# A change to a kernel

A Trainium2 kernel in raw Bass. Each change is traced through the code before it is run; then its result is given, and at the end why.

## The inputs

From the reference program:

~~~python
kernel_name = 'mk_flamingo_gated_d4_seqx_r8_c239d5'
~~~

The reference program's inputs, by name, type and shape:

~~~text
x: float32 [4, 256, 256]
ctx_1024: float32 [4, 256, 128]
fside_BxS2xS2_0: float32 [4, 256, 256]
g_xattn: float32 [4]
g_ffn: float32 [4]
L0_xattn_in_proj_w: float32 [256, 128]
L0_xattn_conv_w: float32 [256, 4]
L0_xattn_conv_b: float32 [256]
L0_xattn_x_proj_w: float32 [40, 256]
L0_xattn_dt_proj_w: float32 [256, 8]
L0_xattn_dt_proj_b: float32 [256]
L0_xattn_A_log: float32 [256, 16]
L0_xattn_D: float32 [256]
L0_ffn_Wr: float32 [8, 256]
L0_ffn_Wg: float32 [8, 176, 256]
L0_ffn_Wu: float32 [8, 176, 256]
L0_ffn_Wd: float32 [8, 256, 176]
L0_ffn_Wsg: float32 [352, 256]
L0_ffn_Wsu: float32 [352, 256]
L0_ffn_Wsd: float32 [256, 352]
L1_ffn_W_up: float32 [1024, 256]
L1_ffn_W_gate: float32 [1024, 256]
L1_ffn_W_down: float32 [256, 1024]
L2_xattn_Wq: float32 [256, 2048]
L2_xattn_Wk: float32 [128, 2048]
L2_xattn_Wv: float32 [128, 2048]
L2_xattn_Wo: float32 [2048, 256]
L2_xattn_gq: float32 [128]
L2_xattn_gk: float32 [128]
L2_ffn_w_gate: float32 [1024, 256]
L2_ffn_w_up: float32 [1024, 256]
L2_ffn_w_down: float32 [256, 1024]
L2_ffn_ln_weight: float32 [1024]
L3_xattn_Wq: float32 [128, 128]
L3_xattn_bq: float32 [128]
L3_xattn_Wk: float32 [128, 128]
L3_xattn_bk: float32 [128]
L3_ffn_w_gate_up: float32 [2048, 256]
L3_ffn_w_proj: float32 [256, 1024]
~~~

## The kernel

This version passes the check below. Parts that the changes do not touch are left out, as marked.

~~~python
from contextlib import ExitStack
import numpy as np
import concourse.bass as bass
from concourse import mybir
F32 = mybir.dt.float32
F32R = mybir.dt.float32r
BF16 = mybir.dt.bfloat16
U32 = mybir.dt.uint32
ALU = mybir.AluOpType
ACT = mybir.ActivationFunctionType
AXX = mybir.AxisListType.X
P = 128
B, S, D = 4, 256, 256
C = 128
NST = 16
DTR = 8
NE, FE, FS = 8, 176, 352
FR = NE * FE
FA = FR + FS
NC1 = (FA + P - 1) // P
NCR = FR // P
F = 1024
NCF = F // P
NH = 16
# ... lines 25 to 37 left out
    def sig(self, key, *label):
        s = self.sem(key)
        seen, n = self.seen[key], self.place[key]
        if label in seen:
            n %= len(seen)
            assert seen[n] == label, (key, label)
        else:
            assert n == len(seen), (key, label)
            seen.append(label)
        self.place[key] = n + 1
        return s, 1
    def at(self, b, key, *label):
        s = self.sem(key)
        if self.known is None:
            return s, 0
        n = self.known[key].index(label) + 1
        if b is None:
            return s, n
        b, ahead = b if isinstance(b, tuple) else (b, 0)
        return s, b * len(self.known[key]) + (ahead * len(self.known[key]) + n)
# ... lines 58 to 60 left out
def interleave(*stages):
    place = {s: next(s) for s in stages}
    while place:
        s = min(place, key=lambda s: place[s])
        at0 = place.pop(s)
        for new in s:
            assert new >= at0
            place[s] = new
            break
def build(nc, a, out, known=None):
    ctx = ExitStack()
    with ctx:
        o = Order(nc, ctx, known)
        sig, at = o.sig, o.at
# ... lines 75 to 85 left out
        identb = sb("identb", [P, P], BF16)
# ... lines 87 to 89 left out
        early = sb("early", [P, FR])
        esel = early[0:72, 0:FR // 2].bitcast(BF16)
        x4, e0 = cut(early, 0, 2, D)
        hT4, e0 = cut(early, e0, 2, S)
        cxT4, e0 = cut(early, e0, S)
        ln_ahead4 = []
        for dims in ((2, 6), (2, 2), (2,), (2,)):
            buf, e0 = cut(early, e0, *dims)
            ln_ahead4.append(buf)
        iota8 = sb("iota8", [P, NE])
# ... lines 100 to 109 left out
        wr = sb("wr", [P, 2, NE])
        first = sb("first", [P, 2 * FA * 2 + NC1 * D])
        wg1, e0 = cut(first, 0, 2, FA)
        wu1, e0 = cut(first, e0, 2, FA)
        wd1, e0 = cut(first, e0, NC1, D)
        wq4, e0 = cut(first, 0, 2, NH * P)
        wk4, e0 = cut(first, e0, NH, P)
        lnw, e0 = cut(first, e0, F)
        kT_tail, e0 = cut(first, e0, 6, S)
        pm_extra, e0 = cut(first, e0, 2, S)
        dg_extra, e0 = cut(first, e0, 2, P)
# ... lines 121 to 139 left out
        fw, e0 = cut(fside, 0, 2, D)
        fwT, e0 = cut(fside, e0, 2, D)
# ... lines 142 to 151 left out
        ssm_u, e0 = cut(sarena, 0, 3, 512)
        sdu, e0 = cut(sarena, e0, 2, S)
        sy, e0 = cut(sarena, e0, 2, S)
        ssm_da = sb("ssm_da", [P, 2, 2, S])
        m4f = m4[:, :, :].rearrange("p a b -> p (a b)")
        sdl, e0 = cut(m4f, 0, 2, S)
        su, e0 = cut(m4f, e0, 2, S)
        zs, e0 = cut(m4f, e0, 2, D)
        cxT0, e0 = cut(m4f, e0, S)
        s_a, e0 = cut(m4f, e0, 2 * S)
        s_b, e0 = cut(m4f, e0, 2 * S)
        s_c, e0 = cut(m4f, e0, 2 * S)
        lnst0, e0 = cut(m4f, e0, 2, 6)
        lnmv0, e0 = cut(m4f, e0, 2, 2)
        lnv0, e0 = cut(m4f, e0, 2)
        lnr0, e0 = cut(m4f, e0, 2)
# ... lines 168 to 181 left out
        lg = sb("lg", [P, 2, NE])
# ... lines 183 to 185 left out
        w1a = sb("w1a", [P, 2, NE])
        w1b = sb("w1b", [P, 2, NE])
# ... lines 188 to 190 left out
        dg2, e0 = cut(arena, 0, 4, P)
        xs2, e0 = cut(arena, e0, 4, D)
        rr2, e0 = cut(arena, e0, 4, D)
        hh2, e0 = cut(arena, e0, 2, D)
        a2a, e0 = cut(arena, e0, 2, P)
        a2, e0 = cut(arena, e0, 2, P)
# ... lines 197 to 203 left out
        qT, e0 = cut(pool0, 0, NH, S)
        kT_head, e0 = cut(pool0, e0, 10, S)
# ... lines 206 to 275 left out
        AT0 = {"in": 1, "ln": 1, "conv": 3, "gate": 3, "silu": 7, "proj": 9, "dt": 11, "plus": 13, "delta": 16}
# ... lines 277 to 299 left out
            def phase_a(b, last):
                one = slice(B - 1, B) if last else bass.ds(b, 1)
                for dst, src in ((cx[:, :, :], "cx"), (cxT[:, :], "cxT"), (fw, "fw"), (fwT, "fwT")):
                    sp.dma_start(flat(dst), a[src][one, :, :].rearrange("o p f -> p (o f)")).then_inc(dma_sem("loadA"), 16)
                if not last:
                    sp.wait_ge(*at(b, "sx.dve", "x", 1))
                    load_ahead(bass.ds(b + 1, 1))
                else:
                    sp.wait_ge(*at(b, "sx.dve", "yg"))
                    for n, src in enumerate(STAGED7):
                        if n:
                            sp.wait_ge(*at(None, "prep.act", "wb", n - 1))
                        sp.dma_start(stage7, a[src]).then_inc(dma_sem("staged7"), 16)
                    sp.wait_ge(*at(None, "prep.act", "wb", 2))
                    sp.wait_ge(*at(b, "s1.pe", "dn", NC1 - 1))
                    sp.dma_start(wq4, a["wq4"].rearrange("p (a b) -> p a b", a=2)).then_inc(dma_sem("w4"), 16)
                    sp.dma_start(wk4, a["wk4"].rearrange("p (a b) -> p a b", a=NH)).then_inc(dma_sem("w4"), 16)
                    sp.dma_start(lnw, a["lnw"]).then_inc(dma_sem("w4"), 16)
                    load_x4(slice(0, 1))
                    sp.wait_ge(*at(b, "s2.dve", "x", 1))
                    load_cx(slice(0, 1))
                    sp.dma_start(wvT, a["wvT"]).then_inc(dma_sem("wvo"), 16)
                    sp.dma_start(wo, a["wo"]).then_inc(dma_sem("wvo"), 16)
                sp.wait_ge(*at(b, "s3.dve", "x", 1))
                sp.dma_start(out[one, :, :].rearrange("o p f -> p (o f)"), flat(xo[:, :, :])).then_inc(dma_sem("storeA"), 16)
                sp.wait_ge(dma_sem("storeA"), b * 16 + 16)
                sp.sem_inc(pace)
            with sp.Fori(0, B - 1) as b:
                phase_a(b, False)
            phase_a(B - 1, True)
            def phase_b(b, last):
                one = slice(B - 1, B) if last else bass.ds(b, 1)
                for dst, src in ((x[:, :, :], out), (cxT[:, :], a["cxT"])):
                    sp.dma_start(flat(dst), src[one, :, :].rearrange("o p f -> p (o f)")).then_inc(dma_sem("loadB"), 16)
                if not last:
                    sp.wait_ge(*at(b, "s4.pe", "kq", NH - 1))
                    load_x4(bass.ds(b + 1, 1))
                    sp.wait_ge(*at(b, "sa.pe", "o", NH - 1))
                    load_cx(bass.ds(b + 1, 1))
                sp.wait_ge(*at(b, "s7.dve", "x", 1))
                sp.dma_start(out[one, :, :].rearrange("o p f -> p (o f)"), flat(xo[:, :, :])).then_inc(dma_sem("storeB"), 16)
                sp.wait_ge(dma_sem("storeB"), b * 16 + 16)
                sp.sem_inc(pace)
            with sp.Fori(0, B - 1) as b:
                phase_b(b, False)
            phase_b(B - 1, True)
            sp.wait_ge(dma_sem("storeB"), 16 * B)
        @block.gpsimd
        def _(pool):
            g = nc.gpsimd
            K = "prep.pool"
            g.memset(mhalf[:, :], -0.5).then_inc(*sig(K, "mh"))
            g.memset(ident[:, :], 0.0).then_inc(*sig(K, "z"))
            g.memset(sel[:, :, :], 0.0).then_inc(*sig(K, "z2"))
            g.memset(ones[:, :], 1.0).then_inc(*sig(K, "ones"))
            g.memset(early[:, :], 0.0).then_inc(*sig(K, "z30"))
            g.memset(w3[:, :, :], 0.0).then_inc(*sig(K, "z31"))
            g.memset(blockmean[:, :], 1.0 / 64).then_inc(*sig(K, "z4"))
            g.memset(phalf[:, :], 0.5).then_inc(*sig(K, "ph"))
            g.memset(eps5[:, :], 1e-5).then_inc(*sig(K, "e5"))
            g.memset(hot[:, :], 0.0).then_inc(*sig(K, "hot0"))
            pool.wait_ge(*at(None, K, "hot0"))
            for i in range(3):
                g.memset(hot[:, 15 + 32 * i:16 + 32 * i], 1.0).then_inc(*sig(K, "hot", i))
            g.memset(xpad[:, :, 0:3], 0.0).then_inc(*sig(K, "xpad"))
            g.memset(ssm_da[:, :, :, 0:1], 0.0).then_inc(*sig(K, "da0"))
            pool.wait_ge(*at(None, K, "da0"))
            g.affine_select(out=ident[:, :], in_=ident[:, :], compare_op=ALU.not_equal, fill=1.0, base=0,
                            pattern=[[-1, P]], channel_multiplier=1).then_inc(*sig(K, "ident"))
            for i in range(3):
                g.affine_select(out=sel[:, :, :], in_=sel[:, :, :], compare_op=ALU.not_equal, fill=1.0,
                                base=-32 * i, pattern=[[-1, NST], [0, P]], channel_multiplier=1
                                ).then_inc(*sig(K, "sel", i))
                pool.wait_ge(*at(None, K, "sel", i))
            lo, hi = blockmean[:, 0:64], blockmean[:, 64:P]
            g.affine_select(out=lo, in_=lo, compare_op=ALU.is_ge, fill=0.0, base=63, pattern=[[0, 64]],
                            channel_multiplier=-1).then_inc(*sig(K, "b0"))
            g.affine_select(out=hi, in_=hi, compare_op=ALU.is_ge, fill=0.0, base=-64, pattern=[[0, 64]],
                            channel_multiplier=1).then_inc(*sig(K, "b1"))
            g.iota(iota8[:, :], [[1, NE]], base=0, channel_multiplier=0,
# ... lines 380 to 396 stand in the diff
                g.tensor_tensor(lnr, lnv, mhalf[:, 0:2], ALU.pow).then_inc(*sig(f"{k}.pool", "lnr"))
            def s0(b):
                yield AT0["ln"]
                ln(b, "s0")
                yield AT0["plus"]
                pool.wait_ge(*at(b, "s0.act", "e1"))
                pool.wait_ge(*at(b, "s0.dve", "g"))
                pool.sem_inc(pace)
                g.tensor_scalar(s_wm, s_e1, 1.0, None, ALU.add).then_inc(*sig("s0.pool", "wm"))
                pool.wait_ge(*at(b, "s0.pool", "wm"))
                pool.wait_ge(*at(b, "s0.dve", "lo"))
                pool.sem_inc(pace)
                g.tensor_scalar(s_w1, s_wm, 1.0, None, ALU.subtract).then_inc(*sig("s0.pool", "w1"))
                yield AT0["plus"] + 1
                pool.wait_ge(*at(b, "s0.pool", "w1"))
                g.tensor_tensor(s_w1, s_e1, s_w1, ALU.subtract).then_inc(*sig("s0.pool", "lost"))
                yield AT0["delta"]
                pool.sem_inc(pace)
                for e in range(2):
                    g.tensor_scalar(sy[:, e, :], su[:, e, :], evec[:, e, 6:7], None, ALU.mult).then_inc(*sig("s0.pool", "yd", e))
                pool.wait_ge(*at(b, "s0.pool", "yd", 1))
                for n in range(NST):
                    yield at_state(n) + 1
                    pool.wait_ge(*at(b, "s0.dve", "hc", n))
                    if n:
                        pool.wait_ge(*at(b, "s0.pool", "y", n - 1))
                    g.tensor_tensor(sy, sy, ssm_u[:, n % 3, :].rearrange("p (e t) -> p e t", e=2), ALU.add).then_inc(*sig("s0.pool", "y", n))
            def s1(b):
                yield AT1["ln"]
                ln(b, "s1")
                for p, c in enumerate(ORDER1):
                    if c < NCR:
                        yield at_chunk(p) + 1
                        pool.wait_ge(*at(b, "s1.dve", "t2", p))
                        pool.wait_ge(*at(b, "r1.act", "wbe", c // 2))
                        if p >= 3:
                            pool.wait_ge(*at(b, "s1.pe", "dn", p - 3))
                        g.tensor_tensor(ac[p % 3][:, :], quarter(t2, p), wb[:, c, :], ALU.mult).then_inc(*sig("s1.pool", "act", p))
            def s2(b):
                yield AT2(0, 0)
                ln(b, "s2")
                for i in range(2):
                    n = 2 - i
                    yield AT2(i, 3)
                    pool.wait_ge(*at(b, "s2.dve", "ratio", i))
                    g.tensor_tensor(v2[:, i, 4:4 + n], v2[:, i, 2:2 + n], phalf[:, 0:n], ALU.pow).then_inc(*sig("s2.pool", "s", i))
            def swiglu(b, k):
                yield AT7["ln"]
                ln(b, k)
                for c in range(NCF):
                    yield at7(c) + 2
                    pool.wait_ge(*at(b, f"{k}.act", "hi", c))
                    if c >= 3:
                        pool.wait_ge(*at(b, f"{k}.pe", "dn", c - 3))
                    g.tensor_tensor(acl[c % 3][:, :], quarter(t2, c), ach[c % 3][:, :].bitcast(F32), ALU.subtract).then_inc(*sig(f"{k}.pool", "lo", c))
                    if k == "s7":
                        pool.wait_ge(*at(b, "s7.act", "sq", c))
                        if c:
                            pool.wait_ge(*at(b, "s7.pool", "ss", c - 1))
                            g.tensor_tensor(ss7[:, :], ss7[:, :], sq4[c % 2], ALU.add).then_inc(*sig("s7.pool", "ss", c))
                        else:
                            pool.sem_inc(pace)
                            g.tensor_copy(ss7[:, :], sq4[0]).then_inc(*sig("s7.pool", "ss", c))
                if k == "s7":
                    yield AT7["end"]
                    pool.wait_ge(*at(b, "s7.dve", "ms"))
                    g.tensor_tensor(s7v[:, 2:4], s7v[:, 0:2], mhalf[:, 0:2], ALU.pow).then_inc(*sig("s7.pool", "r"))
            def s4(b):
                yield AT4["ln"]
                ln(b, "s4")
            def s5(b):
                yield AT5["ln"]
                ln(b, "s5")
                for t in range(2):
                    for f in range(4):
                        c = 4 * t + f
                        yield at5h(c) + 2.6
                        pool.wait_ge(*at(b, "s5.act", "sq", c))
                        part = hs5[t][:, f * S:f * S + S]
                        g.tensor_tensor(part, part, lnw[:, f * S:f * S + S], ALU.mult).then_inc(*sig("s5.pool", "v", c))
                        if f == 0 and t:
                            yield AT5["tail0"] + 1
                            rsqrt5(b, 0)
                yield AT5["tail1"] + 1
                rsqrt5(b, 1)
            def rsqrt5(b, t):
                pool.wait_ge(*at(b, "s5.dve", "ms", t))
                g.tensor_tensor(v5[:, 20 + t:21 + t], v5[:, 18 + t:19 + t], mhalf[:, 0:1], ALU.pow).then_inc(*sig("s5.pool", "r", t))
            def s6(b):
                yield AT6["ln"]
                ln(b, "s6")
            def front(b):
                yield from s1(b)
                yield from s2(b)
                yield from later(swiglu(b, "s3"), A3)
# ... lines 492 to 498 stand in the diff
            pool.wait_ge(dma_sem("w4"), 48)
            def phase_b(b, ahead):
                interleave(rest(b), *([s4((b, 1))] if ahead else []))
                pool.wait_ge(*at(b, "s7.dve", "x", 1))
            def rest(b):
                yield from s5(b)
                yield from s6(b)
                yield from swiglu(b, "s7")
            interleave(s4(0))
            with pool.Fori(0, B - 1) as b:
                phase_b(b, True)
            phase_b(B - 1, False)
        @block.scalar
        def _(act):
            s = nc.scalar
            K = "prep.act"
            act.wait_ge(dma_sem("w0"), NW0)
            s.activation(tg[:, :], gates[:, :], ACT.Tanh).then_inc(*sig(K, "tg"))
            s.activation(nega[:, :, :], evec[:, :, 7:23], ACT.Exp).then_inc(*sig(K, "a"))
            act.wait_ge(*at(None, K, "a"))
            s.activation(nega[:, :, :], nega[:, :, :], ACT.Copy, scale=-1.0).then_inc(*sig(K, "nega"))
            s.activation(tgh[:, :], tg[:, :], ACT.Copy, scale=0.5).then_inc(*sig(K, "tgh"))
            s.activation(hcw[:, :, :], evec[:, :, 0:5], ACT.Copy, scale=0.5).then_inc(*sig(K, "hcw"))
            def ternary():
                for n in range(6):
                    yield at_ternary(n)
                    act.wait_ge(dma_sem(f"staged{n % 2}"), 16 * (n // 2 + 1))
                    if n:
                        act.wait_ge(*at(None, K, "abs", n - 1))
                    s.activation(q7b[2][:, :], stage_slot[n % 2], ACT.Abs, accum_out=wsum[:, n:n + 1]).then_inc(*sig(K, "abs", n))
            def group_ternary():
                for n in range(3):
                    yield at_group(n, -2)
                    act.wait_ge(dma_sem("staged7"), 16 * (n + 1))
                    s.activation(q7b[n][:, :], stage7, ACT.Copy).then_inc(*sig(K, "wb", n))
                    yield at_group(n, -1)
                    act.wait_ge(*at(None, K, "wb", n))
                    if n:
                        act.wait_ge(*at(None, "prep.dve", "q7", n - 1))
                    s.activation(tmpb[0], q7b[n][:, :], ACT.Abs).then_inc(*sig(K, "ab", n))
                    yield at_group(n, 0)
                    s.activation(tmpb[1], q7b[n][:, :], ACT.Sign).then_inc(*sig(K, "sgn", n))
            def evac_hT(b, k, dst=hT[:, :, :], bank=TR):
                act.wait_ge(*at(b, f"{k}.pe", "hT"))
                s.activation(dst, halves(bank), ACT.Copy).then_inc(*sig(f"{k}.act", "hT"))
            def s0(b):
                yield AT0["in"]
                act.wait_ge(*at(b, "s0.pe", "in"))
                s.activation(xpad[:, :, 3:], halves(BC0), ACT.Copy).then_inc(*sig("s0.act", "xpad"))
                yield AT0["gate"]
                act.wait_ge(*at(b, "s0.dve", "h", 1))
                s.activation(zth, zs, ACT.Tanh, scale=0.5).then_inc(*sig("s0.act", "zt"))
                yield AT0["silu"]
                act.wait_ge(*at(b, "s0.dve", "conv"))
                s.activation(sth, hconv, ACT.Tanh).then_inc(*sig("s0.act", "th"))
                yield AT0["proj"]
                act.wait_ge(*at(b, "s0.pe", "dtl"))
                s.activation(dtlo[:, :], BC1[0:DTR, 0:S], ACT.Copy).then_inc(*sig("s0.act", "dtlo"))
                s.activation(bchi[:, :], SX[0:96, :], ACT.Copy).then_inc(*sig("s0.act", "hi"))
                yield AT0["dt"]
                act.wait_ge(*at(b, "s0.pe", "dt"))
                for e in range(2):
                    s.activation(s_e1[:, e * S:e * S + S], BC0[:, e * S:e * S + S], ACT.Abs, bias=evec[:, e, 5:6]).then_inc(*sig("s0.act", "abs", e))
                act.wait_ge(*at(b, "s0.act", "abs", 1))
                s.activation(s_e1, s_e1, ACT.Exp, scale=-1.0).then_inc(*sig("s0.act", "e1"))
                yield AT0["plus"] + 1
                act.wait_ge(*at(b, "s0.pool", "w1"))
                s.activation(s_wm, s_wm, ACT.Ln).then_inc(*sig("s0.act", "l"))
                yield AT0["delta"]
                act.wait_ge(*at(b, "s0.dve", "dl"))
                for n in range(NST):
                    yield at_state(n - 1)
                    if n >= 2:
                        act.wait_ge(*at(b, "s0.dve", "scan", n - 2))
                    for e in range(2):
                        i = s.activation(ssm_da[:, n % 2, e, 1:], sdl[:, e, 1:], ACT.Exp, scale=nega[:, e, n:n + 1])
                    i.then_inc(*sig("s0.act", "da", n))
            def gelu_th(b, k, c, bank, scale):
                act.wait_ge(*at(b, f"{k}.pe", "gu", c))
                if c >= 4:
# ... lines 579 to 707 left out
            def phase_a(b, ahead):
                interleave(routing(b), front(b), s0((b, 1)) if ahead else group_ternary())
                act.wait_ge(*at(b, "s3.dve", "x", 1))
            interleave(s0(0), ternary())
# ... lines 712 to 719 left out
            def phase_b(b, ahead):
                attention(b)
                interleave(rest(b), *([s4((b, 1))] if ahead else []))
# ... lines 723 to 727 left out
            interleave(s4(0))
# ... lines 729 to 732 left out
        def _(pe):
# ... lines 734 to 737 left out
            pe.wait_ge(*at(None, "prep.pool", "identb"))
# ... lines 739 to 767 left out
            def s0(b):
                yield AT0["in"]
                ahead = b[0] * 32 + 64 if isinstance(b, tuple) else 32
                pe.wait_ge(dma_sem("loadS"), ahead)
                for e in range(2):
                    i = mm(BC0[:, e * S:e * S + S], inw[:, e * P:e * P + P], cxT0)
                i.then_inc(*sig("s0.pe", "in"))
                yield AT0["proj"]
                pe.wait_ge(*at(b, "s0.dve", "u"))
                for e in range(2):
                    i = mm(BC1[0:DTR, 0:S], xdt[:, e, :], su[:, e, :], start=e == 0, stop=e == 1)
                for j in range(2):
                    for e in range(2):
                        i = mm(SX[0:96, j * S:j * S + S], xw[:, e, j, :], su[:, e, :], start=e == 0, stop=e == 1)
                i.then_inc(*sig("s0.pe", "dtl"))
                yield AT0["dt"]
                pe.wait_ge(*at(b, "s0.act", "dtlo"))
                for e in range(2):
                    i = mm(BC0[:, e * S:e * S + S], dtw[:, e * P:e * P + P], dtlo[:, :])
                i.then_inc(*sig("s0.pe", "dt"))
                yield AT0["delta"]
                pe.wait_ge(*at(b, "s0.dve", "bc3"))
                for n in range(NST):
                    yield at_state(n - 1)
                    if n >= 2:
                        pe.wait_ge(*at(b, "s0.dve", "hc", n - 2))
                    elif n == 0:
                        pe.wait_ge(*at(b, "s0.act", "abs", 1))
                        pe.wait_ge(*at(b, "s0.dve", "mx", 1))
                    mm(BC[n % 2][:, :], sel[:, n, :], bc3[:, :]).then_inc(*sig("s0.pe", "bc", n))
# ... lines 798 to 803 left out
            def routing(b):
                yield AT1["lg"]
                pe.wait_ge(*at(b, "s1.act", "hT"))
                for t in range(2):
                    for d in range(2):
                        i = mm(TR[:, t * NE:t * NE + NE], hT[:, d, t * P:t * P + P], wr[:, d, :], start=d == 0, stop=d == 1)
# ... lines 810 to 812 left out
                for t in range(2):
                    i = t_.transpose(TRb[0:72, t * P:t * P + P], w3[:, t, :], identb[:, :])
                i.then_inc(*sig("r1.pe", "wT"))
                for j in range(NCR // 2 + 1):
                    yield at_wb(j)
                    pe.wait_ge(*(at(b, "r1.act", "wbe", j - 1) if j else at(b, "r1.act", "wT")))
                    for c in range(2 * j, min(2 * j + 2, NCR)):
                        i = mm(TR[:, c % 2 * S:c % 2 * S + S], esel[:, c * P:c * P + P], w3T[:, :])
# ... lines 821 to 849 left out
            def s2(b):
                yield AT2(0, 2)
                transpose_h(b, "s2")
                for i2 in range(2):
# ... lines 854 to 862 left out
                    for j in range(4):
                        for d in range(n):
                            col = j // 2 * n * S + d * S + j % 2 * P
                            i = t_.transpose(TRb[:, col:col + P], xq2[:, j, d * P:d * P + P], identb[:, :])
# ... lines 867 to 974 left out
            def s5(b):
                yield AT5["qT"]
                pe.wait_ge(*at(b, "s5.dve", "hq"))
                for t in range(2):
                    for d in range(2):
                        i = t_.transpose(TRb[:, d * S + t * P:d * S + t * P + P], hq5[:, t, d * P:d * P + P], identb[:, :])
# ... lines 981 to 983 left out
                def down5(t):
                    pe.wait_ge(*at(b, "s5.dve", "vq", t))
                    bank = (OB if t == 0 else MA)[:, :].bitcast(BF16)
                    for c in range(NCF):
                        i = t_.transpose(bank[:, c * P:c * P + P], vq5[:, t, c * P:c * P + P], identb[:, :])
# ... lines 989 to 1029 left out
            def phase_a(b, ahead):
                finish(b)
                interleave(routing(b), front(b), s0((b, 1)) if ahead else group_ternary())
                pe.wait_ge(*at(b, "s3.dve", "x", 1))
            interleave(s0(0), ternary())
# ... lines 1035 to 1047 left out
            def phase_b(b, ahead):
                attention(b)
                interleave(rest(b), *([s4((b, 1))] if ahead else []))
# ... lines 1051 to 1055 left out
            interleave(s4(0))
# ... lines 1057 to 1060 left out
        def _(dve):
# ... lines 1062 to 1143 left out
            def s0(b):
                K = "s0.dve"
                yield AT0["ln"]
                dve.wait_ge(dma_sem("loadS"), b[0] * 32 + 64 if isinstance(b, tuple) else 32)
                ln_stats(b, "s0", xin)
                yield AT0["ln"] + 1
                ln_apply(b, "s0", xin, zs)
                yield AT0["conv"]
# ... lines 1152 to 1155 left out
                for j in range(1, 4):
                    yield AT0["conv"] + j
# ... lines 1158 to 1162 left out
                yield AT0["silu"]
# ... lines 1164 to 1167 left out
                yield AT0["dt"]
# ... lines 1169 to 1176 left out
                yield AT0["plus"]
# ... lines 1178 to 1182 left out
                yield AT0["plus"] + 1
# ... lines 1184 to 1186 left out
                yield AT0["delta"]
# ... lines 1188 to 1231 left out
            def routing(b):
# ... lines 1233 to 1235 left out
                v.tensor_copy(lg[:, :, :], TR[:, 0:2 * NE].rearrange("p (t e) -> p t e", t=2)).then_inc(*sig(K, "lg"))
# ... lines 1237 to 1265 left out
                v.tensor_copy(w3[:, :, 0:NE], w1b[:, :, :]).then_inc(*sig(K, "whi"))
                dve.wait_ge(*at(b, K, "whi"))
                v.tensor_tensor(w1a[:, :, :], w1b[:, :, :], w3[:, :, 0:NE], ALU.subtract).then_inc(*sig(K, "wrest"))
                dve.wait_ge(*at(b, K, "wrest"))
                v.tensor_copy(w3[:, :, 32:32 + NE], w1a[:, :, :]).then_inc(*sig(K, "wmid"))
                dve.wait_ge(*at(b, K, "wmid"))
                v.tensor_tensor(w3[:, :, 64:64 + NE], w1a[:, :, :], w3[:, :, 32:32 + NE], ALU.subtract).then_inc(*sig(K, "w"))
# ... lines 1273 to 1520 left out
            def phase_a(b, ahead):
                finish(b)
                interleave(routing(b), front(b), s0((b, 1)) if ahead else group_ternary())
            interleave(s0(0), ternary())
# ... lines 1525 to 1527 left out
            def phase_b(b, ahead):
                attention(b)
                interleave(rest(b), *([s4((b, 1))] if ahead else []))
# ... lines 1531 to 1534 left out
            interleave(s4(0))
# ... lines 1536 to 1541 left out
def kernel(**inputs):
# ... lines 1543 to 1550 left out
    wd = np.concatenate([i["L0_ffn_Wd"].transpose(0, 2, 1).reshape(FR, D), i["L0_ffn_Wsd"].T,
                         np.zeros((NC1 * P - FA, D), xp.dtype)])
    tokens = lambda t: t.reshape(B, 2, P, -1).transpose(0, 2, 1, 3).reshape(B, P, -1)
    arrays = {
# ... lines 1555 to 1565 left out
        "wg1": chunks(np.concatenate([i["L0_ffn_Wg"].reshape(FR, D), i["L0_ffn_Wsg"]]).T, 2),
        "wu1": chunks(np.concatenate([i["L0_ffn_Wu"].reshape(FR, D), i["L0_ffn_Wsu"]]).T, 2),
# ... lines 1568 to 1596 left out
~~~

## The check

Each version is built for the chip and then run in the instruction-level simulator with its race detector on. The run must end, and the outputs must be finite and agree with the reference within bounds. A version can fail by a data race, a semaphore race, a deadlock, NaN or inf, wrong values, a read of memory that it has not written, or a refusal by the build. The simulator fills memory that was never written with NaN and refuses most reads of bytes that still belong to an earlier tile. The race detector takes semaphore waits and drains, with what follows from them, as order. Queue order serves between TensorE's matmuls and transposes, except in the row-tile case below; on another engine it does not order a compute instruction's write after an earlier compute instruction's read, whatever the distance. It also counts as data races, when nothing orders them, two engines on one PSUM bank and 32-partition quadrant, reads included; two matmuls from different row tiles of one tiling mode into one bank and quadrant; and two Pool instructions in which different Q7 cores both read or both write the same 16 partitions, the cores being counted from each operand's start partition. A wait on an engine's compute instruction covers its earlier compute instructions. Most reads of SBUF or PSUM bytes last written under another tensor's name are refused, padding included.

## Change 1, to the kernel above

~~~diff
--- before.py
+++ after.py
@@ -380,17 +380,19 @@
                    allow_small_or_imprecise_dtypes=True).then_inc(*sig(K, "iota"))
             pool.wait_ge(*at(None, K, "iota"))
             g.tensor_copy(identb[:, :], ident[:, :]).then_inc(*sig(K, "identb"))
-            pool.wait_ge(*at(None, K, "identb"))
-            for i in range(3):
-                rows = esel[32 * i:32 * i + NE, :]
-                g.memset(rows, 1.0).then_inc(*sig(K, "e0", i))
-                pool.wait_ge(*at(None, K, "e0", i))
-                g.affine_select(out=rows, in_=rows, compare_op=ALU.is_ge, fill=0.0, base=0,
-                                pattern=[[1, FR]], channel_multiplier=-FE).then_inc(*sig(K, "e1", i))
-                pool.wait_ge(*at(None, K, "e1", i))
-                g.affine_select(out=rows, in_=rows, compare_op=ALU.is_ge, fill=0.0, base=FE - 1,
-                                pattern=[[-1, FR]], channel_multiplier=FE).then_inc(*sig(K, "esel", i))
-                pool.wait_ge(*at(None, K, "esel", i))
+            def routes():
+                for i in range(3):
+                    yield AT0["delta"] + 0.1 * i
+                    pool.wait_ge(*at(0, "s0.pool", "yd", 1))
+                    rows = esel[32 * i:32 * i + NE, :]
+                    g.memset(rows, 1.0).then_inc(*sig(K, "e0", i))
+                    pool.wait_ge(*at(None, K, "e0", i))
+                    g.affine_select(out=rows, in_=rows, compare_op=ALU.is_ge, fill=0.0, base=0,
+                                    pattern=[[1, FR]], channel_multiplier=-FE).then_inc(*sig(K, "e1", i))
+                    pool.wait_ge(*at(None, K, "e1", i))
+                    g.affine_select(out=rows, in_=rows, compare_op=ALU.is_ge, fill=0.0, base=FE - 1,
+                                    pattern=[[-1, FR]], channel_multiplier=FE).then_inc(*sig(K, "esel", i))
+                    pool.wait_ge(*at(None, K, "esel", i))
             def ln(b, k):
                 _, _, lnv, lnr = ln_bufs(k)
                 pool.wait_ge(*at(b, f"{k}.dve", "lnv"))
@@ -492,7 +494,7 @@
             def phase_a(b, ahead):
                 interleave(front(b), *([s0((b, 1))] if ahead else []))
                 pool.wait_ge(*at(b, "s3.dve", "x", 1))
-            interleave(s0(0))
+            interleave(s0(0), routes())
             with pool.Fori(0, B - 1) as b:
                 phase_a(b, True)
             phase_a(B - 1, False)
~~~

### Trace

1. The diff, hunk by hunk.
 - Hunk 1 drops `pool.wait_ge(*at(None, K, "identb"))`. It moves the three-pass construction of `esel` (rows 0:8, 32:40 and 64:72 of `early[0:72, 0:704]` seen as BF16, 1408 columns) into a generator `routes()`. The semaphore is still `prep.pool`, with labels `e0`, `e1`, `esel` for i = 0..2. Each pass yields `AT0["delta"] + 0.1 * i` and gains `pool.wait_ge(*at(0, "s0.pool", "yd", 1))`.
 - Hunk 2 turns `interleave(s0(0))` into `interleave(s0(0), routes())`. No buffer, bank or shape changes.

2. Operands of the moved instructions. The memset and both `affine_select` calls are unchanged: SBUF only, 8 partitions from 0, 32 or 64, BF16. The fill of a pass is followed by a wait on `e0`, the first select by a wait on `e1`, the second by a wait on `esel`. Rows 0:8 sit on Q7 core 0, 32:40 on core 2 and 64:72 on core 4. The operations within a pass therefore stay ordered by semaphore, as the Trainium skill's GPSIMD page requires for anything that could cross cores. This place closes.

3. Does the fill of `rows` still come after `g.memset(early[:, :], 0.0)` (label `z30`)? Pool waits for `hot0`, later for `da0`, both issued after `z30`, and a wait on an engine's compute instruction covers its earlier compute instructions. It closes.

4. The removed `identb` wait. What followed it was the `esel` memset, which touches neither `ident` nor `identb`. PE has its own `pe.wait_ge(*at(None, "prep.pool", "identb"))`. Nothing on Pool in the printed lines reads `identb`. The label order in `prep.pool` stays `iota`, `identb`, `e0 0`, `e1 0`, `esel 0`, `e0 1` and so on, since `routes()` emits them in the same sequence, so PE's count for `identb` is the same number as before. It closes.

5. Who reads `esel`, and is the reader still behind it? PE reads it in `routing`: `mm(TR..., esel[:, c * P:c * P + P], w3T[:, :])`. If `interleave(s0(0), routes())` runs to its end, Pool has waited for `esel` 2 before it issues `lnr` of `s1`. DVE's normalisation, the `s1` transpose and `s1.act` `hT` hang on that, and `routing` begins with `pe.wait_ge(*at(b, "s1.act", "hT"))`. The chain would hold provided the Pool queue gets that far.

6. Does it get that far? The new wait names an instruction that Pool itself issues in `s0`: `g.tensor_scalar(sy[:, e, :], ...).then_inc(*sig("s0.pool", "yd", e))`. Pool processes its stream in order, so the wait must stand after that instruction in the emitted stream. The order is set by `interleave`, which is worked by hand next.

7. Start: `place = {s: next(s) for s in stages}`. `s0(0)` first yields `AT0["ln"]` = 1. `routes()` first yields 16 + 0.1 * 0 = 16.0. The dict is {s0: 1, routes: 16.0}, in that order.
 - Trip 1: min is s0. `place.pop(s)` removes it, `ln(b, "s0")` is emitted, and it yields `AT0["plus"]` = 13. `place[s] = new` inserts it again, at the end: {routes: 16.0, s0: 13}.
 - Trip 2: min is s0 (13). It emits `wm` and `w1`, yields 14, and is inserted at the end again.
 - Trip 3: min is s0 (14). It emits `lost`, and yields `AT0["delta"]` = 16: {routes: 16.0, s0: 16}.
 - Trip 4: the keys are 16.0 and 16, equal in Python. `min` returns the first smallest item in iteration order, and a popped and reinserted key iterates last. The first is `routes`.

8. Could the tie go to s0 because it is listed first in the call? Only if its dict position survived, and `place.pop(s)` followed by `place[s] = new` moves it to the end. By trip 4 it has been moved three times and `routes` never. So `routes` resumes first.

9. What is emitted on trip 4: `pool.wait_ge(*at(0, "s0.pool", "yd", 1))`. In the build with `known`, `at` computes n = index + 1. The labels of `s0.pool` in signalling order are `lnr`, `wm`, `w1`, `lost`, `yd 0`, `yd 1`, so n = 6, and with b = 0 the threshold is 0 * len + 6 = 6. The recording build returns 0 for every threshold, so it does not object. `sig` is untroubled as well, because the labels of each key still appear in one order.

10. What increments `s0.pool` before that point: `lnr`, `wm`, `w1`, `lost`, four increments of 1, so the value is at most 4. The two missing increments are the `yd` operations, emitted on trip 5 or later, behind the wait on the same Pool queue. No other engine's printed line signals `s0.pool`; the key belongs to Pool. The semaphore stays at 4 and the wait for 6 is never met.

11. Does the first pass of `routes` come before `yd` on every schedule? The order is fixed when the program is emitted and no timing alters it. After trip 4 `routes` yields 16.1, so s0 (16) would go next; passes i = 1 and 2 would wait legitimately. Only pass 0 stands ahead of the instruction it waits for, and one such wait is enough.

12. Consequence for the others. `s0.pool` `y` never signals and `esel` never completes. DVE and PE, waiting in turn on Pool's work for `s1`, stop too. No race appears ahead of this from the moved lines: before the stalled wait Pool issues exactly its former `s0` operations up to `lost`, only without the `esel` block in front.

13. Weighing. The operands, the label order, the dropped `identb` wait and the reader's chain all close. The self-wait in step 10 is certain on every schedule: Pool needs `s0.pool` at 6 while its own queue holds increments 5 and 6 behind the wait. The forecast is that the run stops with Pool blocked for ever, a deadlock.

Verdict before the run: it deadlocks (chance of passing: 3 in 100).

### Result

The version deadlocked.

~~~text
DeadlockException: Deadlock detected!
simulate(): machine quiescent with 29 timeline(s) still parked — deadlock:
  core 0 I-1049: parked on SemWait { wait: SyncWait { sync_type: semaphore, id: 125, ant_name: Some("s0_dve"), wait_mode: sem_ge_imm, wait_value: Some(38), wait_reg: None }, receive_overhead_ns: 8 }
  core 0 I-2579: parked on SemWait { wait: SyncWait { sync_type: semaphore, id: 125, ant_name: Some("s0_dve"), wait_mode: sem_ge_imm, wait_value: Some(37), wait_reg: None }, receive_overhead_ns: 29 }
[cut]
~~~

## Trying a fix

Steps 7 to 10 found it: `routes` wins the tie at 16, so Pool waits for `s0.pool` at 6 with only 4 signalled. The cut message shows `s0_dve` waits for 38 and 37, likely downstream. Pass 0 needs a later place than `AT0["delta"]`.

~~~diff
--- before.py
+++ after.py
@@ -383,5 +383,5 @@
             def routes():
                 for i in range(3):
-                    yield AT0["delta"] + 0.1 * i
+                    yield AT0["delta"] + 0.1 * (i + 1)
                     pool.wait_ge(*at(0, "s0.pool", "yd", 1))
                     rows = esel[32 * i:32 * i + NE, :]
~~~

At 16, `s0` is now the sole minimum, so both `yd` instructions are emitted before `routes` resumes at 16.1. The wait for 6 then names earlier Pool work, and it also orders `e0` after `identb`, so the dropped wait opens no semaphore race. Label order and counts stay. The remaining risk is a left-out line that waits for `esel` early or uses `early` during `s0`; the trace gives no sign of one. Chance of passing: 88 in 100.

The patched version passed the check.

The run confirms that with `routes` first placed at 16.1 the wait for 6 is met and no second fault shows; the patched version was not run on a chip. The patch cures the fault by emission order and adds no wait. It gives up no part of the change. That the `s0_dve` waits are downstream was a guess at left-out DVE lines, which the pass fits but does not show. No other printed place needs mending.

## Why change 1 failed

The deciding rule is in the code: `interleave` takes the smallest place, and Python's `min` keeps the first of equals, so of two generators at one place the one reinserted last loses the tie; here `s0` had been reinserted and `routes` never. Before the change the `esel` block stood ahead of all of `s0` and waited only for `prep.pool` labels already issued. The Trainium skill's TensorE page gives GPSIMD's queue as strict FIFO, and its hang page lists unsatisfiable semaphore waits as a cause. A chip would hang as well (not run).

The trace in hindsight. The forecast was right, by the true cause. Steps 7 to 10 decided it, and all recount correctly.

Step 2 is false in "32:40 on core 2 and 64:72 on core 4". Cores count from the operand's start partition, so each 8-row operand lies on core 0. The waits between the operations stand regardless.

Step 12 is misplaced in "waiting in turn on Pool's work for `s1`". The visible waits are on `s0_dve`, so the stall likely already lies in `s0`, where Pool's `y` is missing; the DVE lines that would show it are left out.

The patched version supports steps 3 to 5: the `identb` wait stays dropped there, and the body of the moved construction is unchanged.

To carry over. When a generator added to an `interleave` waits on a signal that another generator emits on the same queue, compare their places by hand, ties included: the one reinserted last loses a tie, and a wait emitted before its own queue's increment never ends.
